# Bidirectional decayed scan mixing, gated linear block, and shared plus routed experts

A Trainium2 kernel in raw Bass, and a series of changes to it. Each change is traced through the code, then its result is given.

The first phase runs 32 units, one per batch and channel block: the scalar engine takes exponentials and sigmoids of `K` and `X`, the vector engine runs forward and backward scans with Newton-refined division, and the gated result is split into a high and a low part in `halves`. A linear layer follows one batch behind on the tensor engine, with its results stored to `out` and `rows_dram` and its router logits summed in `acc`. The vector engine then picks four experts per token and computes slot positions, and pool scatters the entries into `slots_dram` while the shared tiles run. The expert phase walks 64 shared tiles and then a run-time number of routed tiles, with rows gathered into `hx` and results added into `out` by accumulating transfers. The five engine programs run apart from each other and are ordered by counting semaphores that are raised by the finished instructions and transfers.

## The inputs

The reference program's inputs, by name, type and shape:

~~~text
x: float32 [4, 1024, 1024]
fside_BxSxS_0: float32 [4, 1024, 1024]
cond_512: float32 [4, 256]
L0_cond_w: float32 [1024]
L0_cond_u: float32 [1024]
L0_ffn_weight: float32 [1024, 1024]
L0_ffn_scale_weight: float32 [1024]
L0_ffn_bias: float32 [1024]
L1_cond_w: float32 [1024]
L1_cond_u: float32 [1024]
L1_ffn_norm_w: float32 [1024]
L1_ffn_router_w: float32 [32, 1024]
L1_ffn_w1: float32 [32, 1024, 1024]
L1_ffn_w2: float32 [32, 512, 1024]
L1_ffn_sg: float32 [1024, 1024]
L1_ffn_su: float32 [1024, 1024]
L1_ffn_sd: float32 [1024, 1024]
~~~

## The kernel

This version passes the check below.

~~~python
import concourse.bass as bass
from concourse import mybir
from contextlib import ExitStack
import numpy as np
BATCH, SEQ, CH, COND = 4, 1024, 1024, 256
EXPERTS, TOPK, INNER = 32, 4, 512
SHARED = 2
P = 128
CB = CH // P
TOK = BATCH * SEQ
TT = TOK // P
ST = SEQ // P
ROUTED_TILES = TOK * TOPK // P + EXPERTS
SLOT_TILES = ROUTED_TILES + 2
SHARED_TILES = SHARED * TT
GROUPS = 6
GC = CB * 2 * INNER // 4
BLOCKS = BATCH * CB
def adaln_moe(nc, x_t, side_t, cond, w_u, lin_w, lin_sb, norm_w, router_t, expert_w, out):
    f32, f32r, bf16 = mybir.dt.float32, mybir.dt.float32r, mybir.dt.bfloat16
    i32, u32 = mybir.dt.int32, mybir.dt.uint32
    ALU, ACT, AX = mybir.AluOpType, mybir.ActivationFunctionType, mybir.AxisListType
    ds = bass.ds
    ratio_dram = nc.dram_tensor("ratio_dram", (BLOCKS * P, SEQ), f32).ap()
    rows_dram = nc.dram_tensor("rows_dram", (TOK + P, CH), f32).ap()
    slots_dram = nc.dram_tensor("slots_dram", (SLOT_TILES * P, 4), i32).ap()
    ctx = ExitStack()
    with ctx:
        def sb(name, cols, dt=f32):
            return ctx.enter_context(nc.sbuf_tensor(name, [P, cols], dt))
        def sem(name):
            return ctx.enter_context(nc.semaphore(name))
        halves = sb("halves", 34 * 1024, f32r)
        PAR = CB * SEQ
        C0HI, C0LO, W0HI, W0LO = 0, 2 * PAR, 4 * PAR, 4 * PAR + 1024
        EW = GROUPS * GC
        whi, wlo = halves[:, 0:EW], halves[:, EW:2 * EW]
        xhi, xlo = halves[:, 2 * EW:2 * EW + 1024], halves[:, 2 * EW + 1024:2 * EW + 2048]
        ahi, alo = halves[:, 2 * EW + 2048:2 * EW + 2560], halves[:, 2 * EW + 2560:2 * EW + 3072]
        w0hi, w0lo = halves[:, W0HI:W0HI + 1024], halves[:, W0LO:W0LO + 1024]
        WORK = EW + 2560 + 4 * SLOT_TILES + 2 * (SHARED_TILES + SLOT_TILES)
        work = sb("work", WORK)
        (K, X, EK, EKV, W, F, G, H, N, WST, XL, C1, RL, RS, ZS) = (
            work[:, i * 1024:(i + 1) * 1024] for i in range(15))
        stage = work[:, 0:EW]
        hx = work[:, EW:EW + 1024]
        y = work[:, EW + 1024:EW + 2048]
        act = work[:, EW + 2048:EW + 2560]
        slots = work[:, EW + 2560:EW + 2560 + 4 * SLOT_TILES].bitcast(i32)
        GT = SHARED_TILES + SLOT_TILES
        gains = work[:, WORK - 2 * GT:WORK]
        LG, CAND, RESET, CNT, INCL = X, EK, XL, C1, H
        HOT = [EKV, W, F, G]
        chosen = N[:, 0:512].bitcast(bf16)
        rms, small, rampf, rev, ramp128, ends = (WST[:, i * 32:(i + 1) * 32] for i in range(6))
        tops = WST[:, 256:256 + TOPK * TT]
        EXP30 = float(np.exp(np.float32(30.0)))
        acc = sb("acc", TT * 33)
        decay = sb("decay", 2 * BLOCKS)
        uu = sb("uu", 2 * CB)
        ww = sb("ww", 2 * CB)
        lsb = sb("lsb", 2 * CB)
        nrm = sb("nrm", CB)
        rw = sb("rw", CB * EXPERTS)
        ident = sb("ident", P)
        ones = sb("ones", 1)
        before = sb("before", P, bf16)
        allb = sb("allb", P, bf16)
        tf = sb("tf", BATCH)
        half_tf = sb("half_tf", BATCH)
        neg_gain = sb("neg_gain", BATCH)
        entry = sb("entry", TT * TOPK * 4, i32)
        where = sb("where", TT * TOPK, i32)
        bounds = sb("bounds", EXPERTS + 1, i32)
        row_idx = sb("row_idx", 1, i32)
        add_idx = sb("add_idx", 1, i32)
        ramp = where[:, 0:EXPERTS]
        put_idx = sb("put_idx", TOPK, i32)
        put_val = sb("put_val", TOPK * 4, i32)
        ps = [ctx.enter_context(nc.psum_tensor(f"ps{i}", [P, 1024], f32)) for i in range(4)]
        ps_x1, ps_z, ps_r, ps_l = ps
        ps_h, ps_xt, ps_y = ps[0], ps[1], ps[2]
        ps_at = [ps[3][:, 0:256], ps[3][:, 512:768]]
        s = {}
        for name in (
            "k_in x_in ramp w0_in xl_in rl_in consts_in cond_in kc ek ekv euk w_diff h_fwd h_bwd h_sum h_all den "
            "g_ln g_inv nf nb n_sum wv_done num newton1 newton2 sig_x gated gated_hi gated_lo ratio ratio_out "
            "w0_hi w0_lo ffn_done x1_pre sig_x1 c1 res sq z r_tr z_tr l_mm r_copy z_copy r_out z_out l_acc "
            "prep prep_act masks rt rt_act rt_mask rt_pe fill_out fill_set add_idx_set gated_raw apart entry_ready put_set put_out "
            "slots_in gains_set w_hi w_lo w1_read w2_read rows_in row_idx_set x_tr x_hi x_lo h_mm "
            "silu_done act_done a_tr a_hi a_lo y_mm y_hi y_lo y_out zero_set zero_out"
        ).split():
            s[name] = sem(name)
        w_in = [sem(f"w_in{q}") for q in range(GROUPS)]
        block = ctx.enter_context(nc.Block())
        def apart(eng):
            eng.sem_inc(s["apart"], 1)
        def shared_loop(eng, weights, tile):
            with eng.Fori(0, SHARED) as j:
                weights(j, j * TT)
                with eng.Fori(j * TT, j * TT + TT) as g:
                    tile(g, j)
        def routed_loop(eng, weights, tile):
            with eng.Fori(0, EXPERTS) as e:
                first = eng.value_load(bounds[0:1, ds(e, 1)], min_val=0, max_val=ROUTED_TILES)
                last = eng.value_load(bounds[0:1, ds(e + 1, 1)], min_val=1, max_val=ROUTED_TILES)
                weights(e + SHARED, first + SHARED_TILES)
                with eng.Fori(first + SHARED_TILES, last + SHARED_TILES) as g:
                    tile(g, e + SHARED)
        @block.sync
        def _(sp):
            sp.dma_start(ww[:, :], w_u[0]).then_inc(s["cond_in"], 16)
            sp.dma_start(work[:, 0:BATCH * COND], cond.to_broadcast([P, BATCH * COND])).then_inc(s["cond_in"], 16)
            for dst, src in ((uu, w_u[1]), (lsb, lin_sb), (nrm, norm_w), (rw, router_t)):
                sp.dma_start(dst[:, :], src).then_inc(s["consts_in"], 16)
            sp.wait_ge(s["prep"], 1)
            def load_unit(u):
                sp.wait_ge(s["wv_done"], 2 * u)
                sp.dma_start(K, side_t[ds(u * P, P), :]).then_inc(s["k_in"], 16)
                sp.wait_ge(s["gated"], u)
                sp.dma_start(X, x_t[ds(u * P, P), :]).then_inc(s["x_in"], 16)
            def load_linear(v, o):
                sp.wait_ge(s["w0_lo"], v)
                sp.dma_start(WST, lin_w[ds(o * P, P), :]).then_inc(s["w0_in"], 16)
                sp.wait_ge(s["r_tr"], v)
                sp.dma_start(XL, x_t[ds(v * P, P), :]).then_inc(s["xl_in"], 16)
                sp.wait_ge(s["l_mm"], v)
                sp.dma_start(RL, ratio_dram[ds(v * P, P), :]).then_inc(s["rl_in"], 16)
            def store_ratio(u):
                sp.wait_ge(s["ratio"], u + 1)
                sp.dma_start(ratio_dram[ds(u * P, P), :], N).then_inc(s["ratio_out"], 16)
            def store_rows(v, b, o):
                rows = out[ds(b * SEQ, SEQ), ds(o * P, P)].rearrange("(t p) c -> p t c", p=P)
                sp.wait_ge(s["r_copy"], v + 1)
                sp.dma_start(rows, RS.rearrange("p (t c) -> p t c", c=P)).then_inc(s["r_out"], 16)
                rows = rows_dram[ds(b * SEQ, SEQ), ds(o * P, P)].rearrange("(t p) c -> p t c", p=P)
                sp.wait_ge(s["z_copy"], v + 1)
                sp.dma_start(rows, ZS.rearrange("p (t c) -> p t c", c=P)).then_inc(s["z_out"], 16)
            with sp.Fori(0, CB) as c:
                load_unit(c)
                store_ratio(c)
            with sp.Fori(1, BATCH) as b:
                with sp.Fori(0, CB) as c:
                    sp.wait_ge(s["ratio_out"], 16 * (b * CB + c))
                    load_linear((b - 1) * CB + c, c)
                    load_unit(b * CB + c)
                    store_ratio(b * CB + c)
                    store_rows((b - 1) * CB + c, b - 1, c)
            sp.wait_ge(s["ratio_out"], 16 * BLOCKS)
            with sp.Fori(0, CB) as c:
                load_linear((BATCH - 1) * CB + c, c)
                store_rows((BATCH - 1) * CB + c, BATCH - 1, c)
            sp.wait_ge(s["zero_set"], 1)
            sp.dma_start(out[TOK:TOK + P, :], K).then_inc(s["zero_out"], 16)
            sp.dma_start(rows_dram[TOK:TOK + P, :], K).then_inc(s["zero_out"], 16)
            sp.wait_ge(s["fill_set"], 2)
            sp.dma_start(slots_dram.rearrange("(t p) w -> p t w", p=P),
                         slots.rearrange("p (t w) -> p t w", w=4)).then_inc(s["fill_out"], 16)
            sp.wait_ge(s["zero_out"], 32)
            sp.wait_ge(s["entry_ready"], 1)
            def weights(j, g):
                for q in range(GROUPS):
                    sp.wait_ge(s["w_lo"], GROUPS * j)
                    sp.dma_start(stage[:, q * GC:(q + 1) * GC],
                                 expert_w[ds((j * GROUPS + q) * P, P), :]).then_inc(w_in[q], 16)
            with sp.Fori(0, SHARED) as j:
                weights(j, None)
            sp.wait_ge(s["put_out"], 16 * TT * TOPK)
            sp.dma_start(slots.rearrange("p (t w) -> p t w", w=4),
                         slots_dram.rearrange("(t p) w -> p t w", p=P)).then_inc(s["slots_in"], 16)
            with sp.Fori(SHARED, SHARED + EXPERTS) as j:
                weights(j, None)
        @block.gpsimd
        def _(pool):
            pool.memset(ident[:, :], 0.0).then_inc(s["masks"], 1)
            pool.memset(allb[:, :], 1.0).then_inc(s["masks"], 1)
            pool.memset(before[:, :], 1.0).then_inc(s["masks"], 1)
            pool.memset(ones[:, :], 1.0).then_inc(s["masks"], 1)
            pool.memset(acc[:, :], 0.0).then_inc(s["masks"], 1)
            pool.wait_ge(s["masks"], 5)
            pool.affine_select(out=ident[:, :], in_=ident[:, :], compare_op=ALU.not_equal, fill=1.0,
                               base=0, pattern=[[-1, P]], channel_multiplier=1).then_inc(s["masks"], 1)
            pool.affine_select(out=before[:, :], in_=before[:, :], compare_op=ALU.is_gt, fill=0.0,
                               base=0, pattern=[[1, P]], channel_multiplier=-1).then_inc(s["masks"], 1)
            pool.iota(ramp, pattern=[[1, EXPERTS]], base=0, channel_multiplier=0).then_inc(s["ramp"], 1)
            pool.iota(entry[:, :].rearrange("p (t k w) -> p t k w", k=TOPK, w=4)[:, :, :, 0],
                      pattern=[[P, TT], [0, TOPK]], base=0, channel_multiplier=1).then_inc(s["ramp"], 1)
            pool.wait_ge(s["z_out"], 16 * BLOCKS)
            pool.wait_ge(s["r_out"], 16 * BLOCKS)
            pool.memset(slots, 0).then_inc(s["fill_set"], 1)
            pool.wait_ge(s["fill_set"], 1)
            pool.iota(slots.rearrange("p (t w) -> p t w", w=4)[:, :, 0], pattern=[[0, SLOT_TILES]],
                      base=TOK, channel_multiplier=1).then_inc(s["fill_set"], 1)
            def load_rows(t):
                pool.dma_start(hx, rows_dram[ds(t * P, P), :]).then_inc(s["rows_in"], 16)
            def gather_rows(g):
                pool.tensor_copy(row_idx[:, :], slots[:, ds((g - SHARED_TILES) * 4, 1)]).then_inc(s["row_idx_set"], 1)
                pool.wait_ge(s["row_idx_set"], g - (SHARED_TILES - 1))
                apart(pool)
                pool.indirect_dma_start(hx, None, rows_dram[:, :],
                                        bass.IndirectOffsetOnAxis(row_idx[:, :].bitcast(u32), 0)).then_inc(s["rows_in"], 16)
            def await_y(g):
                pool.wait_ge(s["y_hi"], g + 1)
                pool.wait_ge(s["y_lo"], g + 1)
                pool.wait_ge(s["y_out"], 16 * g)
            def add_rows(g, t):
                await_y(g)
                pool.dma_start(out[ds(t * P, P), :], y, accum_op=ALU.add).then_inc(s["y_out"], 16)
            def put_entries(t):
                pool.wait_ge(s["put_out"], 16 * TOPK * t)
                pool.tensor_copy(put_idx[:, :], where[:, ds(t * TOPK, TOPK)]).then_inc(s["put_set"], 1)
                pool.tensor_copy(put_val[:, :], entry[:, ds(t * TOPK * 4, TOPK * 4)]).then_inc(s["put_set"], 1)
                pool.wait_ge(s["put_set"], 2 * t + 2)
                for k in range(TOPK):
                    apart(pool)
                    pool.indirect_dma_start(slots_dram[:, :], bass.IndirectOffsetOnAxis(put_idx[:, k:k + 1].bitcast(u32), 0),
                                            put_val[:, 4 * k:4 * k + 4], None).then_inc(s["put_out"], 16)
            pool.wait_ge(s["zero_out"], 32)
            pool.wait_ge(s["fill_out"], 16)
            pool.wait_ge(s["entry_ready"], 1)
            load_rows(0)
            pool.wait_ge(s["x_tr"], 1)
            load_rows(1)
            with pool.Fori(0, TT) as g:
                put_entries(g)
                pool.wait_ge(s["x_tr"], g + 2)
                load_rows((g + 2) % TT)
                add_rows(g, g)
            with pool.Fori(0, TT - 2) as t:
                pool.wait_ge(s["x_tr"], t + (TT + 2))
                load_rows(t + 2)
                add_rows(t + TT, t)
            pool.wait_ge(s["slots_in"], 16)
            for g in range(SHARED_TILES - 2, SHARED_TILES):
                pool.wait_ge(s["x_tr"], g + 2)
                gather_rows(g + 2)
                add_rows(g, g - TT)
            tiles = pool.value_load(bounds[0:1, EXPERTS:EXPERTS + 1], min_val=EXPERTS, max_val=ROUTED_TILES)
            with pool.Fori(SHARED_TILES, tiles + SHARED_TILES) as g:
                pool.wait_ge(s["x_tr"], g + 2)
                gather_rows(g + 2)
                await_y(g)
                pool.tensor_copy(add_idx[:, :], slots[:, ds((g - SHARED_TILES) * 4, 1)]).then_inc(s["add_idx_set"], 1)
                pool.wait_ge(s["add_idx_set"], g - (SHARED_TILES - 1))
                apart(pool)
                pool.indirect_dma_start(out[:, :], bass.IndirectOffsetOnAxis(add_idx[:, :].bitcast(u32), 0),
                                        y, None, compute_op=ALU.add).then_inc(s["y_out"], 16)
            pool.wait_ge(s["rows_in"], (tiles + (SHARED_TILES + 2)) * 16)
            pool.wait_ge(s["y_out"], (tiles + SHARED_TILES) * 16)
        @block.scalar
        def _(sc):
            sc.wait_ge(s["prep"], 1)
            sc.activation(tf[:, :], tf[:, :], ACT.Sigmoid).then_inc(s["prep_act"], 1)
            sc.wait_ge(s["cond_in"], 32)
            sc.activation(ww[:, :], ww[:, :], ACT.Exp).then_inc(s["prep_act"], 1)
            sc.wait_ge(s["prep_act"], 2)
            sc.activation(ww[:, :], ww[:, :], ACT.Exp, scale=-1.0).then_inc(s["prep_act"], 1)
            def split_linear(v):
                sc.wait_ge(s["w0_in"], (v + 1) * 16)
                sc.wait_ge(s["ffn_done"], v)
                sc.activation(w0hi, WST, ACT.Copy).then_inc(s["w0_hi"], 1)
            def unit(u, c, par, freed):
                sc.wait_ge(s["kc"], u + 1)
                sc.activation(EK, EK, ACT.Exp).then_inc(s["ek"], 1)
                def euk(l):
                    sc.wait_ge(s["num"], u * 2 + l)
                    apart(sc)
                    sc.activation(W, K, ACT.Exp, bias=uu[:, ds(c + l * CB, 1)]).then_inc(s["euk"], 1)
                def inverse(l):
                    sc.wait_ge(s["den"], u * 2 + l + 1)
                    sc.activation(G, H, ACT.Ln).then_inc(s["g_ln"], 1)
                    sc.wait_ge(s["g_ln"], u * 2 + l + 1)
                    sc.activation(G, G, ACT.Exp, scale=-1.0).then_inc(s["g_inv"], 1)
                euk(0)
                sc.wait_ge(s["x_in"], (u + 1) * 16)
                sc.activation(X, X, ACT.Sigmoid).then_inc(s["sig_x"], 1)
                inverse(0)
                euk(1)
                sc.wait_ge(s["gated"], u + 1)
                if freed is not None:
                    sc.wait_ge(s["ffn_done"], freed)
                apart(sc)
                sc.activation(halves[:, ds(c * SEQ + par * PAR + C0HI, SEQ)], N, ACT.Copy).then_inc(s["gated_hi"], 1)
                inverse(1)
            def linear(v, o):
                sc.wait_ge(s["x1_pre"], v + 1)
                sc.wait_ge(s["z_tr"], v)
                sc.wait_ge(s["l_mm"], v)
                apart(sc)
                sc.activation(C1, XL, ACT.Sigmoid, bias=lsb[:, ds(o + CB, 1)]).then_inc(s["sig_x1"], 1)
                sc.wait_ge(s["c1"], v + 1)
                sc.activation(RL, C1, ACT.Square).then_inc(s["sq"], 1)
                sc.wait_ge(s["r_tr"], v + 1)
                sc.wait_ge(s["r_out"], v * 16)
                sc.activation(RS, ps_r[:, :], ACT.Copy).then_inc(s["r_copy"], 1)
                sc.wait_ge(s["z_tr"], v + 1)
                sc.wait_ge(s["z_out"], v * 16)
                sc.activation(ZS, ps_z[:, :], ACT.Copy).then_inc(s["z_copy"], 1)
            sc.wait_ge(s["consts_in"], 64)
            with sc.Fori(0, CB) as c:
                unit(c, c, 0, None)
            with sc.Fori(1, BATCH) as b:
                with sc.Fori(0, CB) as c:
                    split_linear(b * CB + c - CB)
                    unit(b * CB + c, c, b % 2, b * CB - CB)
                    linear(b * CB + c - CB, c)
            with sc.Fori(0, CB) as c:
                split_linear(c + (BATCH - 1) * CB)
                linear(c + (BATCH - 1) * CB, c)
            sc.wait_ge(s["rt_mask"], 1)
            sc.activation(rms, rms, ACT.Sqrt).then_inc(s["rt_act"], 1)
            sc.wait_ge(s["rt_mask"], 2)
            sc.activation(tops, tops, ACT.Exp).then_inc(s["rt_act"], 1)
            def split_x(g):
                sc.wait_ge(s["x_tr"], g + 1)
                sc.activation(xhi, ps_xt[:, :], ACT.Copy).then_inc(s["x_hi"], 1)
            def weights(j, g):
                for q in range(GROUPS):
                    sc.wait_ge(w_in[q], (j + 1) * 16)
                    sc.wait_ge(s["w1_read"] if q < 4 else s["w2_read"], g * (4 if q < 4 else 2))
                    sc.activation(whi[:, q * GC:(q + 1) * GC], stage[:, q * GC:(q + 1) * GC],
                                  ACT.Copy).then_inc(s["w_hi"], 1)
            def tile(g, j):
                for a in range(2):
                    sc.wait_ge(s["w1_read"], g * 4 + 2 * a + 2)
                    sc.wait_ge(s["a_tr"], g * 2)
                    apart(sc)
                    sc.activation(act[:, a * 256:a * 256 + 256], ps_h[:, a * 512:a * 512 + 256], ACT.Silu,
                                  scale=gains[:, ds(g + GT, 1)]).then_inc(s["silu_done"], 1)
                for a in range(2):
                    sc.wait_ge(s["a_tr"], g * 2 + a + 1)
                    sc.wait_ge(s["w2_read"], g * 2)
                    sc.activation(ahi[:, a * 256:a * 256 + 256], ps_at[a],
                                  ACT.Copy).then_inc(s["a_hi"], 1)
                split_x(g + 1)
                sc.wait_ge(s["w2_read"], g * 2 + 2)
                sc.wait_ge(s["y_out"], g * 16)
                apart(sc)
                sc.activation(y[:, 0:512], ps_y[:, 0:512], ACT.Copy, scale=gains[:, ds(g, 1)]).then_inc(s["y_hi"], 1)
            split_x(0)
            shared_loop(sc, weights, tile)
            sc.wait_ge(s["gains_set"], 2)
            routed_loop(sc, weights, tile)
        @block.vector
        def _(ve):
            ve.wait_ge(s["cond_in"], 32)
            ve.reduce_sum(tf[:, :], work[:, 0:BATCH * COND].rearrange("p (b d) -> p b d", b=BATCH),
                          axis=AX.X).then_inc(s["prep"], 1)
            ve.wait_ge(s["prep_act"], 3)
            ve.tensor_scalar(half_tf[:, :], tf[:, :], 0.5, 0.5, ALU.mult, ALU.add).then_inc(s["prep"], 1)
            ve.tensor_scalar(neg_gain[:, :], tf[:, :], -0.2, -0.8, ALU.mult, ALU.add).then_inc(s["prep"], 1)
            ve.wait_ge(s["prep"], 3)
            for l in range(2):
                for b in range(BATCH):
                    ve.tensor_scalar(decay[:, l * BLOCKS + b * CB:l * BLOCKS + (b + 1) * CB], ww[:, l * CB:(l + 1) * CB],
                                     half_tf[:, b:b + 1], None, ALU.mult).then_inc(s["prep"], 1)
            ve.wait_ge(s["prep"], 3 + 2 * BATCH)
            ve.wait_ge(s["consts_in"], 64)
            def split_linear(v):
                ve.wait_ge(s["w0_hi"], v + 1)
                ve.tensor_tensor(w0lo, WST, w0hi.bitcast(f32), ALU.subtract).then_inc(s["w0_lo"], 1)
            def unit(u, b, c, par):
                ve.wait_ge(s["k_in"], (u + 1) * 16)
                ve.tensor_scalar(EK, K, 30.0, None, ALU.min).then_inc(s["kc"], 1)
                ve.wait_ge(s["ek"], u + 1)
                ve.tensor_tensor(EKV, EK, K, ALU.mult).then_inc(s["ekv"], 1)
                for l in range(2):
                    n = u * 2 + l
                    d = decay[:, ds(u + l * BLOCKS, 1)].to_broadcast([P, SEQ])
                    ve.tensor_tensor_scan(H, d, EK, 0.0, ALU.mult, ALU.add).then_inc(s["h_fwd"], 1)
                    ve.tensor_tensor_scan(G[:, ::-1], d, EK[:, ::-1], 0.0, ALU.mult, ALU.add).then_inc(s["h_bwd"], 1)
                    ve.wait_ge(s["euk"], n + 1)
                    ve.scalar_tensor_tensor(W, W, EXP30, EK, ALU.min, ALU.subtract).then_inc(s["w_diff"], 1)
                    if l == 0:
                        ve.wait_ge(s["ekv"], u + 1)
                    ve.tensor_tensor_scan(F, d, EKV, 0.0, ALU.mult, ALU.add).then_inc(s["nf"], 1)
                    ve.wait_ge(s["h_bwd"], n + 1)
                    ve.wait_ge(s["h_fwd"], n + 1)
                    ve.tensor_tensor(H, H, G, ALU.add).then_inc(s["h_sum"], 1)
                    if l == 0:
                        ve.wait_ge(s["ratio_out"], u * 16)
                    else:
                        ve.wait_ge(s["gated_hi"], u + 1)
                        ve.tensor_tensor(halves[:, ds(c * SEQ + par * PAR + C0LO, SEQ)], N,
                                         halves[:, ds(c * SEQ + par * PAR + C0HI, SEQ)].bitcast(f32),
                                         ALU.subtract).then_inc(s["gated_lo"], 1)
                        ve.wait_ge(s["gated_lo"], u + 1)
                    ve.tensor_tensor_scan(N[:, ::-1], d, EKV[:, ::-1], 0.0, ALU.mult, ALU.add).then_inc(s["nb"], 1)
                    ve.wait_ge(s["h_sum"], n + 1)
                    ve.wait_ge(s["w_diff"], n + 1)
                    ve.tensor_tensor(H, H, W, ALU.add).then_inc(s["h_all"], 1)
                    ve.wait_ge(s["nf"], n + 1)
                    ve.wait_ge(s["nb"], n + 1)
                    ve.tensor_tensor(F, F, N, ALU.add).then_inc(s["n_sum"], 1)
                    ve.wait_ge(s["h_all"], n + 1)
                    ve.tensor_scalar(H, H, 1e-8, None, ALU.max).then_inc(s["den"], 1)
                    ve.tensor_tensor(W, W, K, ALU.mult).then_inc(s["wv_done"], 1)
                    ve.wait_ge(s["n_sum"], n + 1)
                    ve.wait_ge(s["wv_done"], n + 1)
                    ve.tensor_tensor(F, F, W, ALU.add).then_inc(s["num"], 1)
                    ve.wait_ge(s["g_inv"], n + 1)
                    ve.wait_ge(s["den"], n + 1)
                    ve.tensor_tensor(N, H, G, ALU.mult).then_inc(s["newton1"], 1)
                    ve.wait_ge(s["newton1"], n + 1)
                    ve.scalar_tensor_tensor(N, N, 2.0, G, ALU.subtract, ALU.mult).then_inc(s["newton2"], 1)
                    ve.wait_ge(s["newton2"], n + 1)
                    ve.wait_ge(s["num"], n + 1)
                    ve.scalar_tensor_tensor(N, F, neg_gain[:, ds(b, 1)] if not isinstance(b, int) else neg_gain[:, b:b + 1],
                                            N, ALU.mult, ALU.mult).then_inc(s["gated_raw"] if l == 0 else s["ratio"], 1)
                    if l == 0:
                        ve.wait_ge(s["gated_raw"], u + 1)
                        ve.wait_ge(s["sig_x"], u + 1)
                        ve.tensor_tensor(N, N, X, ALU.mult).then_inc(s["gated"], 1)
            def linear(v, b, o):
                ve.wait_ge(s["ffn_done"], v + 1)
                ve.wait_ge(s["xl_in"], (v + 1) * 16)
                ve.scalar_tensor_tensor(XL, ps_x1[:, :], lsb[:, ds(o, 1)], XL, ALU.mult, ALU.add).then_inc(s["x1_pre"], 1)
                ve.wait_ge(s["sig_x1"], v + 1)
                ve.wait_ge(s["rl_in"], (v + 1) * 16)
                ve.tensor_tensor(C1, C1, RL, ALU.mult).then_inc(s["c1"], 1)
                ve.wait_ge(s["c1"], v + 1)
                ve.scalar_tensor_tensor(XL, XL, lsb[:, ds(o + CB, 1)], C1, ALU.add, ALU.add).then_inc(s["res"], 1)
                ve.wait_ge(s["sq"], v + 1)
                ve.tensor_scalar(C1, C1, nrm[:, ds(o, 1)], None, ALU.mult).then_inc(s["z"], 1)
                ve.wait_ge(s["l_mm"], v + 1)
                part = acc[:, ds(b * (ST * 33), ST * 33)]
                ve.wait_ge(s["l_acc"], v)
                ve.tensor_tensor(part, ps_l[:, 0:ST * 33], part, ALU.add).then_inc(s["l_acc"], 1)
            ve.wait_ge(s["masks"], 5)
            with ve.Fori(0, CB) as c:
                unit(c, 0, c, 0)
            with ve.Fori(1, BATCH) as b:
                with ve.Fori(0, CB) as c:
                    split_linear(b * CB + c - CB)
                    unit(b * CB + c, b, c, b % 2)
                    linear(b * CB + c - CB, b - 1, c)
            with ve.Fori(0, CB) as c:
                split_linear(c + (BATCH - 1) * CB)
                linear(c + (BATCH - 1) * CB, BATCH - 1, c)
            ve.wait_ge(s["ratio_out"], 16 * BLOCKS)
            ve.memset(K, 0.0).then_inc(s["zero_set"], 1)
            ve.wait_ge(s["ramp"], 2)
            ve.wait_ge(s["r_tr"], BLOCKS)
            ve.wait_ge(s["z_tr"], BLOCKS)
            steps = [0]
            def done(instruction):
                steps[0] += 1
                instruction.then_inc(s["rt"], 1)
                ve.wait_ge(s["rt"], steps[0])
            te = lambda a: a.rearrange("p (t e) -> p t e", e=EXPERTS)
            per_t = lambda a: a.rearrange("p (t o) -> p t o", o=1).to_broadcast([P, TT, EXPERTS])
            per_e = lambda a: a.rearrange("p (o e) -> p o e", o=1).to_broadcast([P, TT, EXPERTS])
            acc3 = acc[:, :].rearrange("p (t e) -> p t e", e=EXPERTS + 1)
            ve.wait_ge(s["l_acc"], BLOCKS)
            done(ve.tensor_copy(rampf, ramp))
            done(ve.tensor_scalar(rev, rampf, -1.0, float(EXPERTS), ALU.mult, ALU.add))
            done(ve.tensor_scalar(ramp128, rampf, float(P), None, ALU.mult))
            ve.tensor_scalar(rms, acc3[:, :, EXPERTS], 1.0 / CH, 1e-6, ALU.mult, ALU.add).then_inc(s["rt_mask"], 1)
            ve.wait_ge(s["rt_act"], 1)
            done(ve.reciprocal(rms, rms))
            done(ve.tensor_tensor(te(LG), acc3[:, :, 0:EXPERTS], per_t(rms), ALU.mult))
            for k in range(TOPK):
                top = tops[:, k * TT:(k + 1) * TT]
                done(ve.reduce_max(top, te(LG), axis=AX.X))
                done(ve.tensor_tensor(te(CAND), te(LG), per_t(top), ALU.is_equal))
                done(ve.tensor_tensor(te(CAND), te(CAND), per_e(rev), ALU.mult))
                done(ve.reduce_max(small, te(CAND), axis=AX.X))
                done(ve.tensor_tensor(te(HOT[k]), te(CAND), per_t(small), ALU.is_equal))
                done(ve.scalar_tensor_tensor(LG, HOT[k], -1e30, LG, ALU.mult, ALU.add))
            tops3 = tops.rearrange("p (k t) -> p k t", k=TOPK)
            first = tops[:, 0:TT].rearrange("p (o t) -> p o t", o=1).to_broadcast([P, TOPK, TT])
            done(ve.tensor_copy(small, tops[:, 0:TT]))
            ve.tensor_tensor(tops3, tops3, small.rearrange("p (o t) -> p o t", o=1).to_broadcast([P, TOPK, TT]),
                             ALU.subtract).then_inc(s["rt_mask"], 1)
            done(ve.tensor_tensor(CAND, HOT[0], HOT[1], ALU.add))
            done(ve.tensor_tensor(CAND, CAND, HOT[2], ALU.add))
            ve.tensor_tensor(chosen, CAND, HOT[3], ALU.add).then_inc(s["rt_mask"], 1)
            ve.wait_ge(s["rt_act"], 2)
            done(ve.reduce_sum(small, tops.rearrange("p (k t) -> p t k", k=TOPK), axis=AX.X))
            done(ve.reciprocal(small, small))
            entry4 = entry[:, :].bitcast(f32).rearrange("p (t k w) -> p t k w", k=TOPK, w=4)
            done(ve.tensor_tensor(entry4[:, :, :, 1], tops.rearrange("p (k t) -> p t k", k=TOPK),
                                  small.rearrange("p (t o) -> p t o", o=1).to_broadcast([P, TT, TOPK]), ALU.mult))
            done(ve.tensor_copy(entry4[:, :, :, 2], rms.rearrange("p (t o) -> p t o", o=1).to_broadcast([P, TT, TOPK])))
            done(ve.memset(entry4[:, :, :, 3], 0.0))
            done(ve.memset(gains[:, 0:SHARED_TILES], 1.0))
            for j in range(SHARED):
                done(ve.tensor_copy(gains[:, GT + j * TT:GT + (j + 1) * TT], rms))
            et = lambda a: a.rearrange("p (e t) -> p e t", t=TT)
            by_te = lambda a: a.rearrange("p (e t) -> p t e", t=TT)
            done(ve.memset(RESET, 1.0))
            done(ve.memset(et(RESET)[:, :, 0:1], 0.0))
            ve.wait_ge(s["rt_pe"], 1)
            done(ve.tensor_copy(et(CNT), ps_z[:, :].rearrange("p (t e) -> p e t", e=EXPERTS)))
            done(ve.tensor_tensor_scan(INCL, RESET, CNT, 0.0, ALU.mult, ALU.add))
            done(ve.tensor_tensor(CNT, INCL, CNT, ALU.subtract))
            counts = et(INCL)[:, :, TT - 1:TT].to_broadcast([P, EXPERTS, TT])
            done(ve.tensor_tensor(et(CAND), counts, ramp128.rearrange("p (o t) -> p o t", o=1).to_broadcast([P, EXPERTS, TT]),
                                  ALU.is_gt))
            done(ve.reduce_sum(small, et(CAND), axis=AX.X))
            done(ve.tensor_scalar(small, small, 1.0, None, ALU.max))
            done(ve.memset(rampf, 1.0))
            done(ve.tensor_tensor_scan(ends, rampf, small, 0.0, ALU.mult, ALU.add))
            done(ve.tensor_tensor(small, ends, small, ALU.subtract))
            done(ve.tensor_scalar(small, small, float(P), None, ALU.mult))
            done(ve.memset(bounds[:, 0:1], 0))
            done(ve.tensor_copy(bounds[:, 1:EXPERTS + 1], ends))
            done(ve.tensor_tensor(te(LG), te(ps_x1[:, :]), by_te(CNT), ALU.add))
            done(ve.tensor_tensor(te(LG), te(LG), per_e(small), ALU.add))
            for k in range(TOPK):
                done(ve.tensor_tensor(CAND, HOT[k], LG, ALU.mult))
                done(ve.reduce_sum(small, te(CAND), axis=AX.X))
                done(ve.tensor_copy(where[:, :].rearrange("p (t k) -> p t k", k=TOPK)[:, :, k], small))
            ve.memset(small, 0.0).then_inc(s["entry_ready"], 1)
            def split_x(g):
                ve.wait_ge(s["x_hi"], g + 1)
                ve.tensor_tensor(xlo, ps_xt[:, :], xhi.bitcast(f32), ALU.subtract).then_inc(s["x_lo"], 1)
            def weights(j, g):
                for q in range(GROUPS):
                    ve.wait_ge(s["w_hi"], j * GROUPS + q + 1)
                    ve.tensor_tensor(wlo[:, q * GC:(q + 1) * GC], stage[:, q * GC:(q + 1) * GC],
                                     whi[:, q * GC:(q + 1) * GC].bitcast(f32), ALU.subtract).then_inc(s["w_lo"], 1)
            def tile(g, j):
                for a in range(2):
                    ve.wait_ge(s["silu_done"], g * 2 + a + 1)
                    part = act[:, a * 256:a * 256 + 256]
                    ve.scalar_tensor_tensor(part, ps_h[:, a * 512 + 256:a * 512 + 512], gains[:, ds(g + GT, 1)], part,
                                            ALU.mult, ALU.mult).then_inc(s["act_done"], 1)
                for a in range(2):
                    ve.wait_ge(s["a_hi"], g * 2 + a + 1)
                    ve.tensor_tensor(alo[:, a * 256:a * 256 + 256], ps_at[a],
                                     ahi[:, a * 256:a * 256 + 256].bitcast(f32), ALU.subtract).then_inc(s["a_lo"], 1)
                split_x(g + 1)
                ve.wait_ge(s["w2_read"], g * 2 + 2)
                ve.wait_ge(s["y_out"], g * 16)
                ve.tensor_scalar(y[:, 512:1024], ps_y[:, 512:1024], gains[:, ds(g, 1)], None, ALU.mult).then_inc(s["y_lo"], 1)
            split_x(0)
            shared_loop(ve, weights, tile)
            ve.wait_ge(s["slots_in"], 16)
            slots3 = slots.bitcast(f32).rearrange("p (t w) -> p t w", w=4)
            ve.tensor_copy(gains[:, SHARED_TILES:GT], slots3[:, :, 1]).then_inc(s["gains_set"], 1)
            ve.tensor_copy(gains[:, GT + SHARED_TILES:2 * GT], slots3[:, :, 2]).then_inc(s["gains_set"], 1)
            ve.wait_ge(s["gains_set"], 2)
            routed_loop(ve, weights, tile)
        @block.tensor
        def _(pe):
            pe.wait_ge(s["masks"], 7)
            pe.wait_ge(s["consts_in"], 64)
            def linear(v, par, gated, o):
                pe.wait_ge(s["w0_lo"], v + 1)
                pe.wait_ge(s["w0_hi"], v + 1)
                pe.wait_ge(s["gated_lo"], gated)
                pe.wait_ge(s["gated_hi"], gated)
                pe.wait_ge(s["x1_pre"], v)
                for c in range(CB):
                    for wpart, cpart in ((w0hi, C0HI), (w0hi, C0LO), (w0lo, C0HI)):
                        first = wpart is w0hi and cpart == C0HI and c == 0
                        final = wpart is w0lo and c == CB - 1
                        for h in range(2):
                            last = pe.matmul(ps_x1[:, h * 512:h * 512 + 512], wpart[:, c * P:(c + 1) * P],
                                             halves[:, ds(par * PAR + (cpart + c * SEQ + h * 512), 512)],
                                             start=first, stop=final)
                last.then_inc(s["ffn_done"], 1)
                pe.wait_ge(s["res"], v + 1)
                pe.wait_ge(s["r_copy"], v)
                for t in range(ST):
                    last = pe.transpose(ps_r[:, t * P:(t + 1) * P], XL[:, t * P:(t + 1) * P], ident[:, :])
                last.then_inc(s["r_tr"], 1)
                pe.wait_ge(s["z"], v + 1)
                pe.wait_ge(s["z_copy"], v)
                for t in range(ST):
                    last = pe.transpose(ps_z[:, t * P:(t + 1) * P], C1[:, t * P:(t + 1) * P], ident[:, :])
                last.then_inc(s["z_tr"], 1)
                pe.wait_ge(s["sq"], v + 1)
                pe.wait_ge(s["l_acc"], v)
                for t in range(ST):
                    pe.matmul(ps_l[:, t * 33:t * 33 + 32], C1[:, t * P:(t + 1) * P], rw[:, ds(o * EXPERTS, EXPERTS)],
                              start=True, stop=True)
                    last = pe.matmul(ps_l[:, t * 33 + 32:t * 33 + 33], RL[:, t * P:(t + 1) * P], ones[:, :],
                                     start=True, stop=True)
                last.then_inc(s["l_mm"], 1)
            with pe.Fori(1, BATCH) as b:
                with pe.Fori(0, CB) as c:
                    linear(b * CB + c - CB, (b + 1) % 2, b * CB, c)
            with pe.Fori(0, CB) as c:
                linear(c + (BATCH - 1) * CB, (BATCH - 1) % 2, BLOCKS, c)
            pe.wait_ge(s["rt_mask"], 3)
            pe.wait_ge(s["z_copy"], BLOCKS)
            for h in range(2):
                pe.matmul(ps_x1[:, h * 512:h * 512 + 512], before[:, :], chosen[:, h * 512:h * 512 + 512], start=True, stop=True)
            for h in range(2):
                last = pe.matmul(ps_z[:, h * 512:h * 512 + 512], allb[:, :], chosen[:, h * 512:h * 512 + 512], start=True, stop=True)
            last.then_inc(s["rt_pe"], 1)
            def transpose_x(g):
                pe.wait_ge(s["rows_in"], (g + 1) * 16)
                pe.wait_ge(s["x_lo"], g)
                for c in range(CB):
                    last = pe.transpose(ps_xt[:, c * P:(c + 1) * P], hx[:, c * P:(c + 1) * P], ident[:, :])
                last.then_inc(s["x_tr"], 1)
            def transpose_act(g, a):
                pe.wait_ge(s["act_done"], g * 2 + a + 1)
                for i in range(2):
                    at = a * 256 + i * P
                    last = pe.transpose(ps_at[a][:, i * P:(i + 1) * P], act[:, at:at + P], ident[:, :])
                last.then_inc(s["a_tr"], 1)
            def weights(j, g):
                pass
            def tile(g, j):
                pe.wait_ge(s["x_lo"], g + 1)
                pe.wait_ge(s["act_done"], g * 2)
                for q in range(4):
                    a, kh = q // 2, q % 2
                    pe.wait_ge(s["w_lo"], j * GROUPS + q + 1)
                    for k in range(4):
                        xk = kh * 4 + k
                        rhs = slice(q * GC + k * 512, q * GC + k * 512 + 512)
                        for xp, wp in ((xhi, whi), (xhi, wlo), (xlo, whi)):
                            last = pe.matmul(ps_h[:, a * 512:a * 512 + 512], xp[:, xk * P:(xk + 1) * P], wp[:, rhs],
                                             start=(xk == 0 and xp is xhi and wp is whi), stop=(xk == 7 and xp is xlo))
                    last.then_inc(s["w1_read"], 1)
                transpose_act(g, 0)
                transpose_x(g + 1)
                transpose_act(g, 1)
                pe.wait_ge(s["y_lo"], g)
                pe.wait_ge(s["y_hi"], g)
                for q in range(2):
                    pe.wait_ge(s["w_lo"], j * GROUPS + q + 5)
                    pe.wait_ge(s["a_lo"], g * 2 + q + 1)
                    for k in range(2):
                        for ap_, wp in ((ahi, whi), (ahi, wlo), (alo, whi)):
                            for h in range(2):
                                rhs = (4 + q) * GC + k * 1024 + h * 512
                                last = pe.matmul(ps_y[:, h * 512:h * 512 + 512], ap_[:, (q * 2 + k) * P:(q * 2 + k + 1) * P],
                                                 wp[:, rhs:rhs + 512], start=(q == 0 and k == 0 and ap_ is ahi and wp is whi),
                                                 stop=(q == 1 and k == 1 and ap_ is alo))
                    last.then_inc(s["w2_read"], 1)
            transpose_x(0)
            shared_loop(pe, weights, tile)
            pe.wait_ge(s["entry_ready"], 1)
            routed_loop(pe, weights, tile)
def kernel(x, fside_BxSxS_0, cond_512, L0_cond_w, L0_cond_u, L0_ffn_weight, L0_ffn_scale_weight, L0_ffn_bias,
           L1_cond_w, L1_cond_u, L1_ffn_norm_w, L1_ffn_router_w, L1_ffn_w1, L1_ffn_w2, L1_ffn_sg, L1_ffn_su, L1_ffn_sd):
    import numpy as np
    import concourse.bacc as bacc
    from concourse.bass_utils import run_bass_kernel_spmd
    a = lambda v: np.asarray(v)
    by_partition = lambda v: a(v).reshape(CB, P).T
    blocks = lambda v: np.ascontiguousarray(a(v).transpose(0, 2, 1)).reshape(BLOCKS * P, SEQ)
    up = a(L1_ffn_w1)
    halves = lambda v: [v[:, i * INNER:(i + 1) * INNER] for i in range(SHARED)]
    shared_w1 = [np.concatenate(p, 1) for p in zip(halves(a(L1_ffn_sg)), halves(a(L1_ffn_su)))]
    w1 = np.concatenate([np.stack(shared_w1), up])
    w1 = w1.reshape(-1, 2, 4, P, 2, 2, 256).transpose(0, 5, 1, 3, 2, 4, 6).reshape(-1, 4, P, GC)
    w2 = np.concatenate([a(L1_ffn_sd).reshape(SHARED, INNER, CH), a(L1_ffn_w2)])
    w2 = w2.reshape(-1, 2, 2, P, CH).transpose(0, 1, 3, 2, 4).reshape(-1, 2, P, GC)
    expert_w = np.concatenate([w1, w2], 1).reshape(-1, GC)
    arrays = {
        "x_t": blocks(x),
        "side_t": blocks(fside_BxSxS_0),
        "cond": a(cond_512).reshape(1, -1),
        "w_u": np.stack([np.concatenate([by_partition(L0_cond_w), by_partition(L1_cond_w)], 1),
                         np.concatenate([by_partition(L0_cond_u), by_partition(L1_cond_u)], 1)]),
        "lin_w": a(L0_ffn_weight).reshape(CB, P, CB, P).transpose(0, 3, 2, 1).reshape(CB * P, CH),
        "lin_sb": np.concatenate([by_partition(L0_ffn_scale_weight), by_partition(L0_ffn_bias)], 1),
        "norm_w": by_partition(L1_ffn_norm_w),
        "router_t": a(L1_ffn_router_w).reshape(EXPERTS, CB, P).transpose(2, 1, 0).reshape(P, CB * EXPERTS),
        "expert_w": expert_w,
    }
    arrays = {k: np.ascontiguousarray(v) for k, v in arrays.items()}
    nc = bacc.Bacc("TRN2", target_bir_lowering=False, num_devices=1)
    ins = [nc.dram_tensor(k, v.shape, mybir.dt.from_np(v.dtype), kind="ExternalInput").ap() for k, v in arrays.items()]
    out = nc.dram_tensor("out", (TOK + P, CH), mybir.dt.float32, kind="ExternalOutput").ap()
    adaln_moe(nc, *ins, out)
    r = run_bass_kernel_spmd(nc, [arrays], core_ids=[0])
    return r.results[0]["out"][:TOK].reshape(BATCH, SEQ, CH)
~~~

## The check

Each version is built for the chip and then run in the instruction-level simulator with its race detector on. The run must end, and the outputs must be finite and agree with the reference within bounds. A version can fail by a data race (a PSUM bank conflict among them), a semaphore race, a deadlock, NaN or inf, wrong values, a read of memory that it has not written, or a refusal by the build. The simulator fills memory that was never written with NaN and refuses most reads of bytes that still belong to an earlier tile.

## Change 1, to the kernel above

~~~diff
--- before.py
+++ after.py
@@ -86,7 +86,7 @@
             "k_in x_in ramp w0_in xl_in rl_in consts_in cond_in kc ek ekv euk w_diff h_fwd h_bwd h_sum h_all den "
             "g_ln g_inv nf nb n_sum wv_done num newton1 newton2 sig_x gated gated_hi gated_lo ratio ratio_out "
             "w0_hi w0_lo ffn_done x1_pre sig_x1 c1 res sq z r_tr z_tr l_mm r_copy z_copy r_out z_out l_acc "
-            "prep prep_act masks rt rt_act rt_mask rt_pe fill_out fill_set add_idx_set gated_raw apart entry_ready put_set put_out "
+            "prep prep_act masks rt rt_act rt_mask rt_pe fill_out fill_set add_idx_set gated_raw entry_ready put_set put_out "
             "slots_in gains_set w_hi w_lo w1_read w2_read rows_in row_idx_set x_tr x_hi x_lo h_mm "
             "silu_done act_done a_tr a_hi a_lo y_mm y_hi y_lo y_out zero_set zero_out"
         ).split():
@@ -94,7 +94,7 @@
         w_in = [sem(f"w_in{q}") for q in range(GROUPS)]
         block = ctx.enter_context(nc.Block())
         def apart(eng):
-            eng.sem_inc(s["apart"], 1)
+            eng.wait_ge(s["consts_in"], 64)
         def shared_loop(eng, weights, tile):
             with eng.Fori(0, SHARED) as j:
                 weights(j, j * TT)
~~~

The change drops the semaphore `apart` and makes the helper `apart(eng)` wait for `consts_in` to reach 64 instead of incrementing a semaphore. Two things are to be checked: whether `consts_in` reaches 64 without depending on any engine that waits in `apart`, and whether each instruction that follows an `apart` call builds and stays ordered with a wait in place of the increment ahead of it.

Four sync-queue transfers, into `uu`, `lsb`, `nrm` and `rw`, each carry `.then_inc(s["consts_in"], 16)`, which makes 64. They are issued ahead of `sp.wait_ge(s["prep"], 1)`, the first wait on that queue, so they need nothing from pool or scalar. The scalar engine passes `sc.wait_ge(s["consts_in"], 64)` before its loops. Pool reaches its first `apart(pool)` after `entry_ready`, which the vector engine raises behind its own wait for 64. The count is 64 at every call, so the new wait cannot block.

The key `s["apart"]` stood in one line, the helper's increment, which the change replaces, so the shorter name list builds. Order rests on the waits ahead of each call: `row_idx_set`, `put_set` and `add_idx_set` count the index copies, `num` frees `W`, `gated` and `ffn_done` guard the copy into `halves`, `x1_pre`, `z_tr` and `l_mm` guard the sigmoid into `C1`, `w1_read` and `a_tr` guard the activation into `act`, `w2_read` and `y_out` guard the one into `y`. Those lines and the operands behind them stay. Several waits in a row already precede a register-addressed transfer in `add_rows`, so this form builds.

Verdict: it passes the check.

Result: the version passed the check.

## Change 2, to the kernel above

~~~diff
--- before.py
+++ after.py
@@ -153,7 +153,7 @@
             sp.wait_ge(s["zero_set"], 1)
             sp.dma_start(out[TOK:TOK + P, :], K).then_inc(s["zero_out"], 16)
             sp.dma_start(rows_dram[TOK:TOK + P, :], K).then_inc(s["zero_out"], 16)
-            sp.wait_ge(s["fill_set"], 2)
+            sp.wait_ge(s["fill_set"], 1)
             sp.dma_start(slots_dram.rearrange("(t p) w -> p t w", p=P),
                          slots.rearrange("p (t w) -> p t w", w=4)).then_inc(s["fill_out"], 16)
             sp.wait_ge(s["zero_out"], 32)
~~~

The change lowers the threshold on `fill_set` from 2 to 1 in the wait that precedes the sync queue's store of `slots` to `slots_dram`. Two things are to be checked: whether the pool `iota` into word 0 of `slots` is complete before that store reads it, and whether every padding entry left in `slots_dram` holds a row index from `TOK` upward.

Pool raises `fill_set` twice: `pool.memset(slots, 0)` brings it to 1, and the `pool.iota` into word 0 brings it to 2. The iota itself stands behind `pool.wait_ge(s["fill_set"], 1)`. The changed sync wait therefore opens on the same increment that releases the iota. The other wait just ahead on the sync queue, `zero_set`, counts the vector memset of `K`. The store reads all four words of 162 tiles, word 0 included, while the iota may still be writing word 0 in `work`. Read and write of the same bytes have no order, and this is the data race.

For the padding, 4096 × 4 = 16384 entries are scattered over 162 × 128 = 20736 slots, which leaves 4352. A store that reads early leaves the memset's 0 there instead of a row from `TOK` upward. Padding would then name row 0 repeatedly in one accumulating scatter, where the Trainium skill's "DMA: Bandwidth & Descriptors" says only one addend lands, so a zero can displace a real one. That damage lies downstream; the unordered read at the store is met first.

Verdict: it fails with a data race.

Result: the version failed with a data race.

~~~text
RaceCondition: Single-core race (core 0)
READ(work) without proper synchronization with prior op WRITE(work) which is Pool instruction #16, but this READ is only synchronized with Pool instructions through #15. The current op is SDMA packets on HWDGE queue of SP (qSPDynamicHW) engines 0,1,2,3,4,5,6,7,8,9,10,11,12,13,14,15 (#264 on engine 0).
Prior Instruction I-356 :  PL Iota wait:S[fill_set]>=1 out=[dt.int32@work_set+14848:[[15948, 128], [4, 162]]] pattern=[[0, 162]] base=4096 channel_multiplier=1  update:S[fill_set]++1
Current Instruction I-199 :  SP DMACopy wait:S[fill_set]>=1 out=[dt.int32@slots_dram_set:[[4, 128], [512, 162], [1, 4]]] in=[dt.int32@work_set+14848:[[15948, 128], [4, 162], [1, 4]]] queue=qSPDynamicHW mode=Copy oob_is_err=True cce_op=AluOpType.bypass single_packet=False ant_dge_precooked=True  update:S[fill_out]+=16
~~~

## Change 3, on top of change 1

~~~diff
--- before.py
+++ after.py
@@ -79,8 +79,7 @@
         put_val = sb("put_val", TOPK * 4, i32)
         ps = [ctx.enter_context(nc.psum_tensor(f"ps{i}", [P, 1024], f32)) for i in range(4)]
         ps_x1, ps_z, ps_r, ps_l = ps
-        ps_h, ps_xt, ps_y = ps[0], ps[1], ps[2]
-        ps_at = [ps[3][:, 0:256], ps[3][:, 512:768]]
+        ps_h, ps_xt, ps_y, ps_at = ps[0], ps[1], ps[2], ps[3][:, 512:1024]
         s = {}
         for name in (
             "k_in x_in ramp w0_in xl_in rl_in consts_in cond_in kc ek ekv euk w_diff h_fwd h_bwd h_sum h_all den "
~~~

The change replaces the list of two 256-column views in `ps_at` with one 512-column view, `ps[3][:, 512:1024]`. Two things are to be checked: whether `ps_at[a]` still names a 256-column region on all `P` partitions at each use, and whether the writes of `transpose_act(g, 1)` stay clear of the PSUM bank that the scalar and vector engines read for `a = 0`.

`ps[3]` is declared `[P, 1024]`, so `ps[3][:, 512:1024]` is one view of 128 partitions by 512 columns. On a list, `ps_at[a]` picked a view; on this view an integer picks along the leading axis, the way `w_u[0]` drops the first of three axes to fill `ww[:, :]`. `ps_at[0]` is therefore partition 0 alone, with a single axis of 512 left in the leading place. The scalar block's `tile` pairs it with `ahi[:, a * 256:a * 256 + 256]`, whose leading axis is 128. The activation cannot take 512 partitions in for 128 out, and the build refuses it there. The vector and tensor blocks index `ps_at[a]` too, but they are built after the scalar block.

The bank is a second fault. Both halves would lie in columns 512 to 1023, which are 2048 bytes, one bank. `transpose_act(g, 1)` waits for `act_done` only, while scalar reads half 0. The Trainium skill's "PSUM — Partial Sum Buffer" states that two engines on one bank and quadrant collide even at disjoint columns. It would take a built program to meet that, and the build stops first.

Verdict: the build refuses it.

Result: the version was refused by the build.

~~~text
AssertionError: activation partition size mismatch: AP[0] has 128 partitions, AP[1] has 512 partitions
  line 249, in adaln_moe: @block.scalar
  line 340, in _: shared_loop(sc, weights, tile)
  line 101, in shared_loop: tile(g, j)
  line 332, in tile: sc.activation(ahi[:, a * 256:a * 256 + 256], ps_at[a],
~~~

## Change 4, on top of change 1

~~~diff
--- before.py
+++ after.py
@@ -212,7 +212,6 @@
                 pool.tensor_copy(put_val[:, :], entry[:, ds(t * TOPK * 4, TOPK * 4)]).then_inc(s["put_set"], 1)
                 pool.wait_ge(s["put_set"], 2 * t + 2)
                 for k in range(TOPK):
-                    apart(pool)
                     pool.indirect_dma_start(slots_dram[:, :], bass.IndirectOffsetOnAxis(put_idx[:, k:k + 1].bitcast(u32), 0),
                                             put_val[:, 4 * k:4 * k + 4], None).then_inc(s["put_out"], 16)
             pool.wait_ge(s["zero_out"], 32)
@@ -242,7 +241,6 @@
                 await_y(g)
                 pool.tensor_copy(add_idx[:, :], slots[:, ds((g - SHARED_TILES) * 4, 1)]).then_inc(s["add_idx_set"], 1)
                 pool.wait_ge(s["add_idx_set"], g - (SHARED_TILES - 1))
-                apart(pool)
                 pool.indirect_dma_start(out[:, :], bass.IndirectOffsetOnAxis(add_idx[:, :].bitcast(u32), 0),
                                         y, None, compute_op=ALU.add).then_inc(s["y_out"], 16)
             pool.wait_ge(s["rows_in"], (tiles + (SHARED_TILES + 2)) * 16)
@@ -264,7 +262,6 @@
                 sc.activation(EK, EK, ACT.Exp).then_inc(s["ek"], 1)
                 def euk(l):
                     sc.wait_ge(s["num"], u * 2 + l)
-                    apart(sc)
                     sc.activation(W, K, ACT.Exp, bias=uu[:, ds(c + l * CB, 1)]).then_inc(s["euk"], 1)
                 def inverse(l):
                     sc.wait_ge(s["den"], u * 2 + l + 1)
~~~

The change removes the `apart` call before the scatter in `put_entries`, before the accumulating scatter into `out`, and before the activation in `euk`. Two things are to be checked: whether `put_set`, `add_idx_set` and `num` by themselves order each of these instructions after the writers of its operands, and whether each one builds with the waits or instruction now directly ahead of it.

In `put_entries`, two `pool.tensor_copy` lines raise `put_set` per trip, so `pool.wait_ge(s["put_set"], 2 * t + 2)` covers `put_idx` and `put_val` of trip `t`. `add_idx_set` rises once per routed tile, and at `g` = 64 the threshold `g - (SHARED_TILES - 1)` is 1; `y` is covered by `await_y(g)`. For `euk`, `num` rises at `ve.tensor_tensor(F, F, W, ALU.add)`, the last use of `W` in each pass, and `u * 2 + l` counts all earlier passes. `K` has landed because `kc` follows `k_in`, and `uu` because scalar waits for `consts_in` at 64 before its loops. The three semaphores and these waits cover what is read, and `fill_out`, `r_out`, `zero_out` and the `y_out` in `await_y(g)` cover the earlier writes of `slots_dram` and `out`.

The removed calls waited for `consts_in`, which already holds 64 at each place. The scatters take the static slices `put_idx[:, k:k + 1]` and `add_idx[:, :]`; for `k` = 1 to 3 the previous scatter stands ahead, and each entry has its own slot. `euk` keeps a register-held bias behind a register threshold, the form of the vector's `y_out` wait and its `gains[:, ds(g, 1)]` line. All three build.

Verdict: it passes the check.

Result: the version passed the check.

## Change 5, to the kernel above

~~~diff
--- before.py
+++ after.py
@@ -279,14 +279,12 @@
                 sc.wait_ge(s["gated"], u + 1)
                 if freed is not None:
                     sc.wait_ge(s["ffn_done"], freed)
-                apart(sc)
                 sc.activation(halves[:, ds(c * SEQ + par * PAR + C0HI, SEQ)], N, ACT.Copy).then_inc(s["gated_hi"], 1)
                 inverse(1)
             def linear(v, o):
                 sc.wait_ge(s["x1_pre"], v + 1)
                 sc.wait_ge(s["z_tr"], v)
                 sc.wait_ge(s["l_mm"], v)
-                apart(sc)
                 sc.activation(C1, XL, ACT.Sigmoid, bias=lsb[:, ds(o + CB, 1)]).then_inc(s["sig_x1"], 1)
                 sc.wait_ge(s["c1"], v + 1)
                 sc.activation(RL, C1, ACT.Square).then_inc(s["sq"], 1)
~~~

The change removes the `apart` call before the scalar engine's copy of `N` into `halves` and before its sigmoid into `C1`. Two things are to be checked: whether the copy, with its register-held offset into `halves`, builds and stays ordered behind `gated` and `ffn_done`, and whether the sigmoid, with its register-held offset into `lsb`, does so behind `x1_pre`, `z_tr` and `l_mm`.

`gated` rises once per unit at `ve.tensor_tensor(N, N, X, ALU.mult)`, so `sc.wait_ge(s["gated"], u + 1)` puts the copy after the write of `N`. Batch `b` writes half `b % 2` of `halves`, last read by the linear steps of batch `b - 2`, which bring `ffn_done` to 8(b − 1); `freed` is `b * CB - CB`, the same number. Batches 0 and 1 fill their halves for the first time. The offset reaches 8192 + 7168, and 1024 more ends at 16384, where `C0LO` begins. A wait stands directly ahead of register offsets into `halves` in the vector's `gated_hi` and subtract pair as well, so the copy builds and stays ordered.

The sigmoid reads `XL` behind `x1_pre` at `v + 1`. It overwrites `C1` behind `z_tr` and `l_mm` at `v`, which count the tensor engine's last reads of `C1` for the previous step. `lsb` landed before `sc.wait_ge(s["consts_in"], 64)`. The vector's `x1_pre` line already takes `lsb[:, ds(o, 1)]` directly behind a wait. The removed call only raised `apart`, whose key stands in the helper alone, so both instructions keep their order.

Verdict: it passes the check.

Result: the version passed the check.

## Change 6, to the kernel above

~~~diff
--- before.py
+++ after.py
@@ -94,7 +94,7 @@
         w_in = [sem(f"w_in{q}") for q in range(GROUPS)]
         block = ctx.enter_context(nc.Block())
         def apart(eng):
-            eng.sem_inc(s["apart"], 1)
+            eng.wait_ge(s["consts_in"], 64)
         def shared_loop(eng, weights, tile):
             with eng.Fori(0, SHARED) as j:
                 weights(j, j * TT)
~~~

The change makes the helper `apart(eng)` wait for `consts_in` to reach 64 where it incremented `apart`, and leaves the semaphore `apart` allocated. Two things are to be checked: whether every instruction that follows an `apart` call builds and stays ordered with a wait there, and whether `consts_in` is certain to reach 64 and stay there for the pool and scalar engines.

Eight lines call `apart`, three on pool and five on scalar, and each stands behind waits of its own. The gather follows `row_idx_set`, which is 1 at tile 64, with `x_tr` freeing `hx`. The scatters follow `put_set` at `2 * t + 2` and `add_idx_set`. `euk` follows `num` at `u * 2 + l`, the copy follows `gated` and `ffn_done`, and the sigmoid follows `x1_pre`, `z_tr` and `l_mm`. The expert activations follow `w1_read` with `a_tr` and `w2_read` with `y_out`. Those lines stay, and the operands are untouched. `add_rows` already puts three waits ahead of a register-addressed transfer, so a further wait is a buildable form and order is kept.

`consts_in` is raised by the four transfers into `uu`, `lsb`, `nrm` and `rw`, 16 each, issued before the sync queue's first wait. Every update is an increment, so 64 is reached and kept. Scalar waits for it once before its loops; pool's calls follow `entry_ready`, raised by the vector engine behind its own wait for 64. `apart` stays allocated and idle, as one of 94 semaphores. The waits open at once.

Verdict: it passes the check.

Result: the version passed the check.

## Change 7, on top of change 5

~~~diff
--- before.py
+++ after.py
@@ -279,12 +279,14 @@
                 sc.wait_ge(s["gated"], u + 1)
                 if freed is not None:
                     sc.wait_ge(s["ffn_done"], freed)
+                apart(sc)
                 sc.activation(halves[:, ds(c * SEQ + par * PAR + C0HI, SEQ)], N, ACT.Copy).then_inc(s["gated_hi"], 1)
                 inverse(1)
             def linear(v, o):
                 sc.wait_ge(s["x1_pre"], v + 1)
                 sc.wait_ge(s["z_tr"], v)
                 sc.wait_ge(s["l_mm"], v)
+                apart(sc)
                 sc.activation(C1, XL, ACT.Sigmoid, bias=lsb[:, ds(o + CB, 1)]).then_inc(s["sig_x1"], 1)
                 sc.wait_ge(s["c1"], v + 1)
                 sc.activation(RL, C1, ACT.Square).then_inc(s["sq"], 1)
@@ -333,7 +335,6 @@
                 split_x(g + 1)
                 sc.wait_ge(s["w2_read"], g * 2 + 2)
                 sc.wait_ge(s["y_out"], g * 16)
-                apart(sc)
                 sc.activation(y[:, 0:512], ps_y[:, 0:512], ACT.Copy, scale=gains[:, ds(g, 1)]).then_inc(s["y_hi"], 1)
             split_x(0)
             shared_loop(sc, weights, tile)
@@ -382,7 +383,6 @@
                         ve.tensor_tensor(halves[:, ds(c * SEQ + par * PAR + C0LO, SEQ)], N,
                                          halves[:, ds(c * SEQ + par * PAR + C0HI, SEQ)].bitcast(f32),
                                          ALU.subtract).then_inc(s["gated_lo"], 1)
-                        ve.wait_ge(s["gated_lo"], u + 1)
                     ve.tensor_tensor_scan(N[:, ::-1], d, EKV[:, ::-1], 0.0, ALU.mult, ALU.add).then_inc(s["nb"], 1)
                     ve.wait_ge(s["h_sum"], n + 1)
                     ve.wait_ge(s["w_diff"], n + 1)
~~~

The change restores two `apart` calls, removes the one before the activation into `y`, and removes the vector engine's wait on `gated_lo` before the backward scan into `N`. Two things are to be checked: whether the activation into `y` builds and stays ordered behind `w2_read` and `y_out`, and whether the subtract into `halves` has finished reading `N` before the scan overwrites it.

`w2_read` rises twice per tile on matmuls into `ps_y`, the second time when it is complete, and `y_out` rises 16 per tile when an add has read `y`. The activation into `y` keeps `sc.wait_ge(s["w2_read"], g * 2 + 2)` and `sc.wait_ge(s["y_out"], g * 16)`. The vector's own half of `y` takes `gains[:, ds(g, 1)]` directly behind the same `y_out` wait, so the form builds. This place holds without the increment.

In the `l` = 1 pass the subtract reads `N`, writes the low part into `halves` and raises `gated_lo`. The next vector line is now the scan into `N[:, ::-1]`. The last vector completion known there is the backward scan into `G`, from `h_bwd`; three more instructions and then the subtract lie beyond it. `gated_hi` counts the scalar engine's read of `N`, a different read. The Trainium skill's "VectorE: DVE Perf Modes" holds a Vector instruction until earlier ones finish only on a change of start quadrant or a pointer-scalar case. Here every operand starts at partition 0, so the scan is not held. It overwrites `N` while the subtract may still be reading it, a data race on `work`.

Verdict: it fails with a data race.

Result: the version failed with a data race.

~~~text
RaceCondition: Single-core race (core 0)
WRITE(work) without proper synchronization with prior op READ(work) which is DVE instruction #34, but this WRITE is only synchronized with DVE instructions through #30.
Prior Instruction I-1074 : DVE TensorTensor out=[dt.float32r@halves_set:R[DVE_tmp_1085][[34816, 128], [1, 1024]]] in=[dt.float32@work_set+8192:[[15948, 128], [1, 1024]], dt.float32@halves_set:R[DVE_tmp_1079][[34816, 128], [1, 1024]]] op=AluOpType.subtract  update:S[gated_lo]++1
[cut]
~~~
